# A change to a kernel

A Trainium2 kernel in Tile for eight cores. Each change is traced through the code before it is run; then its result is given, and at the end why.

## The inputs

From the reference program:

~~~python
kernel_name = 'mk_seq_preln_d1_jaxref_r4_28f100'
_drawn_inputs = setup_float32
def setup_float32(seed: int=0):
    np.random.seed(seed)
    _w = jnp.asarray
    def _L0_attn_setup():
        import jax, jax.numpy as jnp
        import numpy as np
        D = 512
        EPS = 1e-05
        def _hgrn_scan(a, b):
            def comb(c1, c2):
                a1, b1 = c1
                a2, b2 = c2
                return (a1 * a2, b1 * a2 + b2)
            _, h = jax.lax.associative_scan(comb, (a, b), axis=1)
            return h
        key = jax.random.key(0)
        ks = jax.random.split(key, 6)
        B, T = (4, 1024)
        gain = 2 ** (-2.5)
        scale = gain * np.sqrt(6.0 / (D + D))
        def w(k):
            return jax.random.uniform(k, (D, D), jnp.float32, -scale, scale)
        return {'hidden_states': jax.random.normal(ks[0], (B, T, D), jnp.float32), 'Wi': w(ks[1]), 'Wf': w(ks[2]), 'Wg': w(ks[3]), 'Wo': w(ks[4]), 'g_norm_weight': jnp.ones((D,), jnp.float32)}
    _L0_attn_in = _L0_attn_setup()
    def _L0_ffn_setup():
        import jax, jax.numpy as jnp
        import numpy as np
        B_, S_, H_, O_ = (4, 512, 512, 512)
        E_, R_ = (8, 16)
        LORA_ALPHA = 16.0
        key = jax.random.key(0)
        ks = jax.random.split(key, 5)
        x = jax.random.normal(ks[0], (B_, S_, H_), dtype=jnp.float32)
        W = jax.random.normal(ks[1], (O_, H_), dtype=jnp.float32) * 0.02
        gate_w = jax.random.normal(ks[2], (E_, H_), dtype=jnp.float32) * 0.02
        A = jax.random.normal(ks[3], (E_, R_, H_), dtype=jnp.float32) * 0.02
        B = jax.random.normal(ks[4], (E_, O_, R_), dtype=jnp.float32) * 0.02
        return {'x': x, 'W': W, 'gate_w': gate_w, 'A': A, 'B': B}
    _L0_ffn_in = _L0_ffn_setup()
    _d = {'L0_attn_hidden_states': _L0_attn_in['hidden_states'], 'L0_attn_Wi': _L0_attn_in['Wi'], 'L0_attn_Wf': _L0_attn_in['Wf'], 'L0_attn_Wg': _L0_attn_in['Wg'], 'L0_attn_Wo': _L0_attn_in['Wo'], 'L0_attn_g_norm_weight': _L0_attn_in['g_norm_weight'], 'L0_ffn_W': _L0_ffn_in['W'], 'L0_ffn_gate_w': _L0_ffn_in['gate_w'], 'L0_ffn_A': _L0_ffn_in['A'], 'L0_ffn_B': _L0_ffn_in['B']}
    _x0 = _d['L0_attn_hidden_states']
    _d['L0_attn_hidden_states'] = jax.random.normal(jax.random.fold_in(jax.random.key(0), 1), (2, 2048, 512), dtype=_x0.dtype)
    del _x0
    return _d
def setup_float32(seed=0):
    import zlib
    import numpy as np
    out = dict(_drawn_inputs(seed))
    spreads = {'L0_attn_g_norm_weight': (1.0, 0.6)}
    factors = {'L0_attn_Wf': 4.79}
    for name, (base, spread) in spreads.items():
        noise = np.random.default_rng([zlib.crc32(name.encode()), seed]).standard_normal(out[name].shape)
        drawn = base * np.exp(spread * noise) if base else spread * noise
        out[name] = jnp.asarray(drawn.astype(out[name].dtype))
    for name, factor in factors.items():
        out[name] = (out[name] * factor).astype(out[name].dtype)
    return out
def setup_inputs():
    return {k: jnp.asarray(v).astype(jnp.bfloat16) for k, v in setup_float32(0).items()}
~~~

## The kernel

This version passes the check below.

~~~python
import contextlib
import concourse.bass as bass
import concourse.tile as tile
from concourse import mybir
from concourse.libnrt import PhysicalAddress, get_dma_mask_from_physical, logical_to_physical_core_id
from concourse.kernels.custom_comms.operand import DstId, remote_transfer
from concourse.masks import make_identity
BF = mybir.dt.bfloat16
F32 = mybir.dt.float32
U32 = mybir.dt.uint32
ALU = mybir.AluOpType
ACT = mybir.ActivationFunctionType
AX = mybir.AxisListType
ENG = mybir.EngineType
NT = 4
EPS = 1e-5
COLS = [[(0, 256), (256, 512)], [(0, 512)], [(0, 512)], [(0, 512)]]
NP = sum(len(c) for c in COLS)
def input_shard_spec():
    return {"L0_attn_hidden_states": ("core_a", ("core_b", "hbm"), None)}
def _peer(arm, rank):
    root = arm.logical - arm.logical % 8
    ph = logical_to_physical_core_id(root + rank, arm.node_id_4 & 1, trn_type="TRN2")
    pa = PhysicalAddress.from_phys(ph, node_id=arm.node_id_4)
    return pa, get_dma_mask_from_physical(arm.pa.phys, ph)
def kernel(tc, ins, outs):
    nc = tc.nc
    x = ins["L0_attn_hidden_states"]
    out = outs[0]
    ov = out.rearrange("b (c t p) d -> p (b c) t d", c=4, t=NT, p=128)
    kview = lambda w: w.rearrange("(k p) e -> p k e", p=128)
    with (
        tc.tile_pool(name="sb", bufs=1) as sb,
        tc.tile_pool(name="pm", bufs=4, space=bass.MemoryType.PSUM) as pm,
        tc.tile_pool(name="pt", bufs=2, space=bass.MemoryType.PSUM) as pt,
        tc.tile_pool(name="pq", bufs=2, space=bass.MemoryType.PSUM) as pq,
        contextlib.ExitStack() as man,
    ):
        man.enter_context(tc.manual_schedule(engines={ENG.PE, ENG.Activation, ENG.DVE, ENG.Pool, ENG.SP}))
        xt = [sb.tile([128, 512], BF, name=f"xt{t}") for t in range(NT)]
        W = {n: sb.tile([128, 4, 512], BF, name=n) for n in ("wf", "wi", "wg", "wo")}
        gn = sb.tile([128, 4], BF, name="gn")
        aw = sb.tile([128, 512], BF, name="aw")
        gw = sb.tile([8, 512], BF, name="gw")
        bw = sb.tile([128, 4, 8, 16], BF, name="bw")
        bv = ins["L0_ffn_B"].rearrange("e (k p) r -> k p e r", p=128)
        for i, t in enumerate((0, 2, 1, 3)):
            (nc.sync, nc.scalar)[i % 2].dma_start(out=xt[t][:], in_=x[0, t * 128:(t + 1) * 128, :])
        nc.sync.dma_start(out=W["wf"][:], in_=kview(ins["L0_attn_Wf"]))
        nc.sync.dma_start(out=W["wi"][:], in_=kview(ins["L0_attn_Wi"]))
        wT = sb.tile([128, 4, 512], BF, name="wT")
        for k in range(4):
            nc.sync.dma_start_transpose(out=wT[:, k, :], in_=ins["L0_ffn_W"][:, k * 128:(k + 1) * 128])
        nc.sync.dma_start(out=W["wg"][:], in_=kview(ins["L0_attn_Wg"]))
        nc.sync.dma_start(out=W["wo"][:], in_=kview(ins["L0_attn_Wo"]))
        nc.sync.dma_start(out=gn[:], in_=ins["L0_attn_g_norm_weight"].rearrange("(k p) -> p k", p=128))
        nc.sync.dma_start(out=aw[:], in_=ins["L0_ffn_A"].rearrange("e r h -> (e r) h"))
        nc.sync.dma_start(out=gw[:], in_=ins["L0_ffn_gate_w"][:, :])
        for k in range(4):
            nc.sync.dma_start(out=bw[:, k], in_=bv[k])
        zero = sb.tile([128, 512], BF, name="zero")
        nc.vector.memset(zero[:], 0.0)
        ident = sb.tile([128, 128], BF, name="ident")
        make_identity(nc, ident[:])
        ones = sb.tile([128, 1], BF, name="ones")
        nc.gpsimd.memset(ones[:], 1.0 / 512.0)
        onesq = sb.tile([128, 128], BF, name="onesq")
        nc.gpsimd.memset(onesq[:], 1.0)
        epst = sb.tile([128, 1], F32, name="epst")
        nc.gpsimd.memset(epst[:], EPS)
        mhalf = sb.tile([128, 4], F32, name="mhalf")
        nc.gpsimd.memset(mhalf[:], -0.5)
        iota8 = sb.tile([128, 8], U32, name="iota8")
        nc.gpsimd.iota(iota8[:], [[1, 8]], base=0, channel_multiplier=0, allow_small_or_imprecise_dtypes=True)
        xs = sb.tile([128, 4, 8], F32, name="xs")
        nc.gpsimd.memset(xs[:, 0, :], 0.0)
        nc.gpsimd.memset(xs[:, 1:4, 0:4], 1.0)
        nc.gpsimd.memset(xs[:, 1:4, 4:8], 0.0)
        recv = [sb.tile([128, 7, hi - lo], BF, name=f"recv{t}_{lo}") for t in range(NT) for lo, hi in COLS[t]]
        warm = pm.tile([128, 512], F32, name="mm")
        for _ in range(9):
            nc.tensor.matmul(warm[:], zero[:, 0:128], zero[:], start=True, stop=True)
        st = {t: sb.tile([128, 6], F32, name=f"st{t}") for t in (0, 1, 3)}
        mv = {t: sb.tile([128, 2], F32, name=f"mv{t}") for t in (0, 1, 3)}
        sd = [sb.tile([128, 1], F32, name=f"sd{t}") for t in range(NT)]
        rs = [sb.tile([128, 1], F32, name=f"rs{t}") for t in range(NT)]
        xn = [sb.tile([128, 512], BF, name=f"xn{t}") for t in range(NT)]
        xnT = [sb.tile([128, 4, 256], BF, name=f"xnT{h}") for h in range(2)]
        junk = sb.tile([128, 512], BF, name="junk")
        sum2 = sb.tile([128, 1], F32, name="sum2")
        ssq2 = sb.tile([128, 1], F32, name="ssq2")
        nm2 = sb.tile([128, 1], F32, name="nmx")
        def bn(t):
            nc.vector.bn_stats(st[t][:], xt[t][:])
        def agg(t):
            nc.vector.bn_aggr(mv[t][:], st[t][:])
        def std(t):
            nc.scalar.activation(sd[t][:], mv[t][:, 1:2], ACT.Sqrt, bias=epst[:])
        def norm(t):
            if t == 2:
                nc.vector.tensor_scalar(xn[t][:], xt[t][:], nm2[:], rs[t][:], ALU.add, ALU.mult)
            else:
                nc.vector.tensor_scalar(xn[t][:], xt[t][:], mv[t][:, 0:1], rs[t][:], ALU.subtract, ALU.mult)
        def tr1(t, eng):
            tp = pt.tile([128, 4, 128], BF, name="tp")
            for k in range(4):
                nc.tensor.transpose(tp[:, k, :], xn[t][:, k * 128:(k + 1) * 128], ident[:])
            for _ in range(2):
                nc.tensor.matmul(warm[:], zero[:, 0:128], zero[:], start=True, stop=True)
            eng(xnT[t // 2][:, :, (t % 2) * 128:(t % 2) * 128 + 128], tp[:])
        dum = sb.tile([128, 2], F32, name="dum")
        nc.scalar.activation(dum[:, 0:1], epst[:], ACT.Sqrt)
        nc.scalar.activation(junk[:], xt[2][:], ACT.Identity, accum_out=sum2[:])
        bn(0)
        agg(0)
        std(0)
        bn(1)
        nc.vector.tensor_scalar(nm2[:], sum2[:], -1.0 / 512.0, None, ALU.mult)
        nc.scalar.activation(junk[:], xt[2][:], ACT.Square, bias=nm2[:], accum_out=ssq2[:])
        bn(3)
        nc.vector.reciprocal(rs[0][:], sd[0][:])
        agg(1)
        agg(3)
        norm(0)
        std(1)
        std(3)
        nc.scalar.activation(sd[2][:], ssq2[:], ACT.Sqrt, bias=epst[:], scale=1.0 / 512.0)
        nc.vector.reciprocal(rs[1][:], sd[1][:])
        nc.vector.reciprocal(rs[3][:], sd[3][:])
        norm(1)
        nc.vector.reciprocal(rs[2][:], sd[2][:])
        tr1(0, nc.scalar.copy)
        tr1(1, nc.scalar.copy)
        norm(3)
        norm(2)
        nc.scalar.activation(dum[:, 1:2], epst[:], ACT.Silu)
        tr1(3, nc.vector.tensor_copy)
        tr1(2, nc.vector.tensor_copy)
        gnf = sb.tile([128, 4], F32, name="gnf")
        with tc.collective(
            replica_groups=[list(range(8))], shared_outs=[xs[:]] + [r[:] for r in recv], sems=1 + NP
        ) as cc:
            aa = sb.tile([128, 4, 512], F32, name="aa")
            na = sb.tile([128, 4, 512], BF, name="na")
            pp = sb.tile([128, 4, 512], F32, name="pp")
            hh = sb.tile([128, 4, 512], F32, name="hh")
            bb = sb.tile([128, 4, 512], BF, name="bb")
            si = sb.tile([128, 4, 512], BF, name="si")
            sg = sb.tile([128, 4, 512], BF, name="sg")
            st8 = sb.tile([128, 8], F32, name="st8")
            wos = sb.tile([128, 4, 512], BF, name="wos")
            def proj_half(ps, w, e, h):
                for k in range(4):
                    nc.tensor.matmul(ps[:, h * 256:h * 256 + 256], w[:, k, e * 128:(e + 1) * 128], xnT[h][:, k, :],
                                     start=k == 0, stop=k == 3)
            th = sb.tile([128, 4, 512], F32, name="thf")
            fps, ips = {}, {}
            def alloc(e):
                fps[e] = pm.tile([128, 512], F32, name="mm")
                ips[e] = pm.tile([128, 512], F32, name="mm")
            def fgate(e):
                nc.scalar.activation(th[:, e, :], fps[e][:], ACT.Tanh, scale=0.5)
                nc.scalar.activation(aa[:, e, :], th[:, e, :], ACT.Copy, scale=0.5, bias=0.5)
                nc.gpsimd.tensor_scalar(na[:, e, :], th[:, e, :], -0.5, 0.5, ALU.mult, ALU.add)
            def igate(e):
                nc.scalar.activation(si[:, e, :], ips[e][:], ACT.Silu)
            def pscan(e):
                nc.vector.tensor_tensor_scan(pp[:, e, :], aa[:, e, :], zero[:], 1.0, ALU.mult, ALU.add)
            def hscan(e, eng):
                eng.tensor_tensor(bb[:, e, :], si[:, e, :], na[:, e, :], ALU.mult)
                nc.vector.tensor_tensor_scan(hh[:, e, :], aa[:, e, :], bb[:, e, :], 0.0, ALU.mult, ALU.add)
            alloc(0)
            alloc(1)
            proj_half(fps[0], W["wf"], 0, 0)
            proj_half(fps[1], W["wf"], 1, 0)
            proj_half(fps[0], W["wf"], 0, 1)
            proj_half(ips[0], W["wi"], 0, 0)
            proj_half(ips[0], W["wi"], 0, 1)
            proj_half(fps[1], W["wf"], 1, 1)
            proj_half(ips[1], W["wi"], 1, 0)
            proj_half(ips[1], W["wi"], 1, 1)
            for e in range(4):
                if e >= 2:
                    alloc(e)
                    for h in range(2):
                        proj_half(fps[e], W["wf"], e, h)
                    for h in range(2):
                        proj_half(ips[e], W["wi"], e, h)
                fgate(e)
                igate(e)
                if e < 3:
                    pscan(e)
                hscan(e, nc.gpsimd)
                if e == 2:
                    nc.vector.tensor_copy(st8[:, 0:3].unsqueeze(2), pp[:, 0:3, 511:512])
                if e == 0:
                    nc.vector.tensor_copy(gnf[:], gn[:])
            q1 = sb.tile([128, 256], F32, name="q1")
            q2 = sb.tile([128, 128], F32, name="q2")
            q3 = sb.tile([128, 64], F32, name="q3")
            nc.gpsimd.tensor_tensor(q1[:], aa[:, 3, 0:256], aa[:, 3, 256:512], ALU.mult)
            nc.gpsimd.tensor_tensor(q2[:], q1[:, 0:128], q1[:, 128:256], ALU.mult)
            nc.gpsimd.tensor_tensor(q3[:], q2[:, 0:64], q2[:, 64:128], ALU.mult)
            nc.vector.tensor_copy(st8[:, 4:8].unsqueeze(2), hh[:, :, 511:512])
            nc.vector.tensor_reduce(st8[:, 3:4], q3[:], axis=AX.X, op=ALU.mult)
            for arm in tc.SwitchCoreId([ENG.Pool]):
                rank = arm.logical % 8
                c = rank % 4
                if c < 3:
                    tr = []
                    for i, dst in enumerate(range(rank + 1, rank - c + 4)):
                        pa, _ = _peer(arm, dst)
                        tr.append(remote_transfer(
                            dst_ids=[DstId(rid=pa.rid, pnc=pa.pnc)], dma_engine_mask=0x1F << (5 * i),
                            remote_sem=cc.sems[0].sem, src=st8[:], dst=xs[:, 1 + c, :]))
                    cc.remote_dma_fused(tr)
                else:
                    cc.wait_entry_barrier(synchronizes=[xs[:]])
                if c > 0:
                    cc.wait_inc(cc.sems[0], 5 * c, acquire=[xs[:]])
            pscan(3)
            gps = [pm.tile([128, 512], F32, name="mm") for e in range(4)]
            def gproj(h):
                for e in range(4):
                    proj_half(gps[e], W["wg"], e, h)
                    nc.scalar.activation(sg[:, e, h * 256:h * 256 + 256], gps[e][:, h * 256:h * 256 + 256], ACT.Silu)
            for k in range(4):
                nc.gpsimd.tensor_scalar(wos[:, k, :], W["wo"][:, k, :], gnf[:, k:k + 1], 1.0, ALU.mult, ALU.mult)
            gproj(0)
            agT = sb.tile([128, 4, 136], BF, name="agT")
            tp = pt.tile([128, 4, 136], BF, name="tp")
            for k in range(4):
                nc.tensor.transpose(tp[:, k, 0:128], aw[:, k * 128:(k + 1) * 128], ident[:])
                nc.tensor.transpose(tp[:, k, 128:136], gw[:, k * 128:(k + 1) * 128], ident[0:8, 0:8])
            nc.scalar.copy(agT[:], tp[:])
            bT = sb.tile([128, 512], BF, name="bT")
            tp = pt.tile([128, 4, 128], BF, name="tp")
            for o in range(4):
                nc.tensor.transpose(tp[:, o, :], bw[:, o].rearrange("p e r -> p (e r)"), ident[:])
            nc.scalar.activation(bT[:], tp[:].rearrange("p o q -> p (o q)"), ACT.Copy, scale=8.0)
            gproj(1)
            hin = sb.tile([128, 4, 4], F32, name="hin")
            for e in range(4):
                nc.vector.tensor_tensor_scan(hin[:, e, :], xs[:, :, e], xs[:, :, 4 + e], 0.0, ALU.mult, ALU.add)
            ob = sb.tile([128, NT, 4, 128], BF, name="ob")
            osq = sb.tile([128, NT, 4, 128], BF, name="osq")
            uu = sb.tile([128, NT, 4, 128], BF, name="uu")
            small = {}
            def sm(n, t, w=1, dt=F32):
                if (n, t) not in small:
                    small[n, t] = sb.tile([128, w], dt, name=f"{n}{t}")
                return small[n, t]
            big = {}
            def bg(n, t, shape, dt=BF):
                if (n, t) not in big:
                    big[n, t] = sb.tile(shape, dt, name=f"{n}{t}")
                return big[n, t]
            acc, hl, fo, ssp, tpx, hpx = {}, {}, {}, {}, {}, {}
            V, S, P, T = nc.vector, nc.scalar, nc.gpsimd, nc.tensor
            tsl = lambda t: slice(t * 128, t * 128 + 128)
            def o(t, es=range(4)):
                for e in es:
                    V.scalar_tensor_tensor(ob[:, t, e, :], pp[:, e, tsl(t)], hin[:, e, 3:4], hh[:, e, tsl(t)], ALU.mult, ALU.add)
            def sq(t, es=range(4)):
                for e in es:
                    S.activation(osq[:, t, e, :], ob[:, t, e, :], ACT.Square)
            def u(t):
                V.tensor_tensor(uu[:, t], ob[:, t], sg[:, :, tsl(t)], ALU.mult)
            def wo(t):
                acc[t] = pm.tile([128, 512], F32, name="mm")
                for e in range(4):
                    T.matmul(acc[t][:], uu[:, t, e, :], wos[:, e, :], start=e == 0, stop=e == 3)
            def ssm(t):
                ssp[t] = pq.tile([128, 1], F32, name="hl")
                for e in range(4):
                    T.matmul(ssp[t][:], osq[:, t, e, :], ones[:], start=e == 0, stop=e == 3)
            def sse(t):
                V.tensor_scalar(sm("sse", t)[:], ssp[t][:], EPS, None, ALU.add)
            def rpow(t):
                P.tensor_tensor(sm("r", t)[:], sm("sse", t)[:], mhalf[:, 0:1], ALU.pow)
            def x1f(t):
                V.scalar_tensor_tensor(bg("x1", t, [128, 512])[:], acc[t][:], sm("r", t)[:], xt[t][:], ALU.mult, ALU.add,
                                       accum_out=sm("s1", t)[:])
            def dg(t):
                V.tensor_scalar(bg("dg", t, [128, 128])[:], ident[:], sm("s1", t)[:], -1.0 / 512.0, ALU.mult, ALU.mult)
            def nm(t):
                V.tensor_scalar(sm("nm", t)[:], sm("s1", t)[:], -1.0 / 512.0, None, ALU.mult)
            def vsq(t):
                S.activation(bg("sqj", t, [128, 512])[:], bg("x1", t, [128, 512])[:], ACT.Square, bias=sm("nm", t)[:],
                             accum_out=sm("vq", t)[:])
            def vpow(t):
                P.tensor_scalar(sm("v2", t)[:], sm("vq", t)[:], 1.0 / 512.0, EPS, ALU.mult, ALU.add)
                P.tensor_tensor(sm("rs2", t)[:], sm("v2", t)[:], mhalf[:, 0:1], ALU.pow)
            def tr(t):
                x1 = bg("x1", t, [128, 512])
                tpx[t] = pt.tile([128, 4, 128], F32, name="tp")
                for k in range(4):
                    T.matmul(tpx[t][:, k, :], x1[:, k * 128:(k + 1) * 128], ident[:], start=k == 0, stop=False)
            def trc(t):
                T.matmul(tpx[t][:], onesq[:], bg("dg", t, [128, 128])[:].unsqueeze(1).to_broadcast([128, 4, 128]),
                         start=False, stop=True)
            def xtv(t):
                S.copy(bg("xT", t, [128, 4, 128])[:], tpx[t][:])
            def hlm(t):
                hl[t] = pq.tile([128, 136], F32, name="hl")
                for k in range(4):
                    T.matmul(hl[t][:], bg("xT", t, [128, 4, 128])[:, k, :], agT[:, k, :], start=k == 0, stop=k == 3)
            def wm_(t):
                fo[t] = pm.tile([128, 512], F32, name="mm")
                for k in range(4):
                    T.matmul(fo[t][:], bg("xT", t, [128, 4, 128])[:, k, :], wT[:, k, :], start=k == 0, stop=False)
            def g1(t):
                V.max(sm("m8", t, 8)[:], hl[t][:, 128:136])
            def g2(t):
                V.tensor_scalar(sm("nb", t)[:], sm("m8", t, 8)[:, 0:1], sm("m8", t, 8)[:, 1:2], -0.5, ALU.add, ALU.mult)
                V.max_index(sm("ix", t, 8, U32)[:], sm("m8", t, 8)[:], hl[t][:, 128:136])
            def g3(t):
                V.tensor_tensor(sm("nbr", t)[:], sm("nb", t)[:], sm("rs2", t)[:], ALU.mult)
            def tanh(t):
                S.activation(sm("th", t, 8)[:], hl[t][:, 128:136], ACT.Tanh, bias=sm("nbr", t)[:], scale=sm("rs2", t)[:])
            def g4(t):
                V.tensor_tensor(
                    bg("kk", t, [128, 2, 8], F32)[:], iota8[:].unsqueeze(1).to_broadcast([128, 2, 8]),
                    sm("ix", t, 8, U32)[:, 0:2].unsqueeze(2).to_broadcast([128, 2, 8]), ALU.is_equal)
            def g5(t):
                kk = bg("kk", t, [128, 2, 8], F32)
                V.tensor_tensor(sm("k2", t, 8)[:], kk[:, 0, :], kk[:, 1, :], ALU.add)
            def g6(t):
                V.scalar_tensor_tensor(sm("wm", t, 8)[:], sm("th", t, 8)[:], 1.0, sm("k2", t, 8)[:], ALU.add, ALU.mult)
            def g7(t):
                V.tensor_tensor(
                    bg("hw", t, [128, 8, 16])[:], hl[t][:, 0:128].rearrange("p (e r) -> p e r", r=16),
                    sm("wm", t, 8)[:].unsqueeze(2).to_broadcast([128, 8, 16]), ALU.mult)
            def hpm(t):
                hpx[t] = pt.tile([128, 128], BF, name="tp")
                T.transpose(hpx[t][:], bg("hw", t, [128, 8, 16])[:].rearrange("p e r -> p (e r)"), ident[:])
            def htv(t):
                S.copy(bg("hT", t, [128, 128])[:], hpx[t][:])
            def bm(t):
                T.matmul(fo[t][:], bg("hT", t, [128, 128])[:], bT[:], start=False, stop=True)
            def fin(t, i=0):
                lo, hi = COLS[t][i]
                n = sum(len(COLS[j]) for j in range(t)) + i
                ot = bg("ot", n, [128, hi - lo])
                V.scalar_tensor_tensor(ot[:], fo[t][:, lo:hi], sm("rs2", t)[:], bg("x1", t, [128, 512])[:, lo:hi], ALU.mult, ALU.add)
                for arm in tc.SwitchCoreId([ENG.Pool, ENG.SP]):
                    rank = arm.logical % 8
                    if rank == 0:
                        nc.sync.dma_start(out=ov[:, 0, t, lo:hi], in_=ot[:])
                        cc.wait_entry_barrier(synchronizes=[recv[n][:]])
                        cc.wait_inc(cc.sems[1 + n], 3 * 16 + 4 * 8, acquire=[recv[n][:]])
                        nc.sync.dma_start(out=ov[:, 1:8, t, lo:hi], in_=recv[n][:])
                    else:
                        pa, mask = _peer(arm, 0)
                        cc.remote_dma(recv[n][:, rank - 1, :], ot[:], remote_sem=cc.sems[1 + n],
                                      pid=pa.pnc, routing_id=pa.rid, dma_engine_mask=mask)
            man.close()
            o(0)
            sq(0)
            u(0)
            ssm(0)
            wo(0)
            sse(0)
            rpow(0)
            o(1)
            u(1)
            sq(1)
            ssm(1)
            wo(1)
            x1f(0)
            dg(0)
            nm(0)
            vsq(0)
            vpow(0)
            tr(0)
            trc(0)
            sse(1)
            rpow(1)
            xtv(0)
            hlm(0)
            wm_(0)
            o(2)
            x1f(1)
            sq(2)
            tr(1)
            g1(0)
            dg(1)
            trc(1)
            g2(0)
            nm(1)
            g3(0)
            tanh(0)
            g4(0)
            u(2)
            g5(0)
            g6(0)
            g7(0)
            hpm(0)
            xtv(1)
            htv(0)
            vsq(1)
            vpow(1)
            hlm(1)
            bm(0)
            ssm(2)
            o(3, [0, 1])
            g1(1)
            g2(1)
            fin(0, 0)
            if len(COLS[0]) > 1:
                fin(0, 1)
            wo(2)
            wm_(1)
            sse(2)
            rpow(2)
            g3(1)
            tanh(1)
            g4(1)
            o(3, [2])
            g5(1)
            o(3, [3])
            sq(3)
            g6(1)
            g7(1)
            hpm(1)
            htv(1)
            x1f(2)
            dg(2)
            nm(2)
            u(3)
            tr(2)
            trc(2)
            bm(1)
            xtv(2)
            vsq(2)
            vpow(2)
            ssm(3)
            wo(3)
            fin(1)
            sse(3)
            rpow(3)
            hlm(2)
            wm_(2)
            x1f(3)
            g1(2)
            dg(3)
            g2(2)
            nm(3)
            g3(2)
            tanh(2)
            tr(3)
            trc(3)
            g4(2)
            g5(2)
            xtv(3)
            g6(2)
            g7(2)
            hpm(2)
            htv(2)
            vsq(3)
            vpow(3)
            bm(2)
            hlm(3)
            wm_(3)
            fin(2)
            g1(3)
            g2(3)
            g3(3)
            tanh(3)
            g4(3)
            g5(3)
            g6(3)
            g7(3)
            hpm(3)
            htv(3)
            bm(3)
            fin(3)
~~~

## The check

Each version is built for the chip and then run in the instruction-level simulator with its race detector on. The run must end, and the outputs must be finite and agree with the reference within bounds. A version can fail by a data race, a semaphore race, a deadlock, NaN or inf, wrong values, a read of memory that it has not written, or a refusal by the build. The simulator fills memory that was never written with NaN and refuses most reads of bytes that still belong to an earlier tile. Tile gives a tile its slot at its first write; tiles of one tag take their slots in the order in which the code first writes them, while other ready work may be reordered; a deadlock over slots is found when the kernel is built.

## Change 1, to the kernel above

~~~diff
--- before.py
+++ after.py
@@ -14,8 +14,7 @@
 ENG = mybir.EngineType
 NT = 4
 EPS = 1e-5
-COLS = [[(0, 256), (256, 512)], [(0, 512)], [(0, 512)], [(0, 512)]]
-NP = sum(len(c) for c in COLS)
+NP = 2 * NT
 def input_shard_spec():
     return {"L0_attn_hidden_states": ("core_a", ("core_b", "hbm"), None)}
 def _peer(arm, rank):
@@ -65,7 +64,7 @@
         ones = sb.tile([128, 1], BF, name="ones")
         nc.gpsimd.memset(ones[:], 1.0 / 512.0)
         onesq = sb.tile([128, 128], BF, name="onesq")
-        nc.gpsimd.memset(onesq[:], 1.0)
+        nc.gpsimd.memset(onesq[:], -1.0 / 512.0)
         epst = sb.tile([128, 1], F32, name="epst")
         nc.gpsimd.memset(epst[:], EPS)
         mhalf = sb.tile([128, 4], F32, name="mhalf")
@@ -76,7 +75,7 @@
         nc.gpsimd.memset(xs[:, 0, :], 0.0)
         nc.gpsimd.memset(xs[:, 1:4, 0:4], 1.0)
         nc.gpsimd.memset(xs[:, 1:4, 4:8], 0.0)
-        recv = [sb.tile([128, 7, hi - lo], BF, name=f"recv{t}_{lo}") for t in range(NT) for lo, hi in COLS[t]]
+        recv = [sb.tile([128, 7, 256], BF, name=f"recv{n}") for n in range(NP)]
         warm = pm.tile([128, 512], F32, name="mm")
         for _ in range(9):
             nc.tensor.matmul(warm[:], zero[:, 0:128], zero[:], start=True, stop=True)
@@ -105,8 +104,6 @@
             tp = pt.tile([128, 4, 128], BF, name="tp")
             for k in range(4):
                 nc.tensor.transpose(tp[:, k, :], xn[t][:, k * 128:(k + 1) * 128], ident[:])
-            for _ in range(2):
-                nc.tensor.matmul(warm[:], zero[:, 0:128], zero[:], start=True, stop=True)
             eng(xnT[t // 2][:, :, (t % 2) * 128:(t % 2) * 128 + 128], tp[:])
         dum = sb.tile([128, 2], F32, name="dum")
         nc.scalar.activation(dum[:, 0:1], epst[:], ACT.Sqrt)
@@ -190,19 +187,17 @@
                 igate(e)
                 if e < 3:
                     pscan(e)
-                hscan(e, nc.gpsimd)
+                hscan(e, nc.vector if e == 0 else nc.gpsimd)
                 if e == 2:
                     nc.vector.tensor_copy(st8[:, 0:3].unsqueeze(2), pp[:, 0:3, 511:512])
                 if e == 0:
                     nc.vector.tensor_copy(gnf[:], gn[:])
             q1 = sb.tile([128, 256], F32, name="q1")
             q2 = sb.tile([128, 128], F32, name="q2")
-            q3 = sb.tile([128, 64], F32, name="q3")
             nc.gpsimd.tensor_tensor(q1[:], aa[:, 3, 0:256], aa[:, 3, 256:512], ALU.mult)
             nc.gpsimd.tensor_tensor(q2[:], q1[:, 0:128], q1[:, 128:256], ALU.mult)
-            nc.gpsimd.tensor_tensor(q3[:], q2[:, 0:64], q2[:, 64:128], ALU.mult)
             nc.vector.tensor_copy(st8[:, 4:8].unsqueeze(2), hh[:, :, 511:512])
-            nc.vector.tensor_reduce(st8[:, 3:4], q3[:], axis=AX.X, op=ALU.mult)
+            nc.vector.tensor_reduce(st8[:, 3:4], q2[:], axis=AX.X, op=ALU.mult)
             for arm in tc.SwitchCoreId([ENG.Pool]):
                 rank = arm.logical % 8
                 c = rank % 4
@@ -258,14 +253,19 @@
             acc, hl, fo, ssp, tpx, hpx = {}, {}, {}, {}, {}, {}
             V, S, P, T = nc.vector, nc.scalar, nc.gpsimd, nc.tensor
             tsl = lambda t: slice(t * 128, t * 128 + 128)
-            def o(t, es=range(4)):
+            def o(t, n, es):
+                sl = slice(t * 128, (t + n) * 128)
                 for e in es:
-                    V.scalar_tensor_tensor(ob[:, t, e, :], pp[:, e, tsl(t)], hin[:, e, 3:4], hh[:, e, tsl(t)], ALU.mult, ALU.add)
-            def sq(t, es=range(4)):
+                    V.scalar_tensor_tensor(
+                        ob[:, t:t + n, e, :], pp[:, e, sl].rearrange("p (n q) -> p n q", n=n), hin[:, e, 3:4],
+                        hh[:, e, sl].rearrange("p (n q) -> p n q", n=n), ALU.mult, ALU.add)
+            def sq(t, es):
                 for e in es:
                     S.activation(osq[:, t, e, :], ob[:, t, e, :], ACT.Square)
+            def sqa(t, n):
+                S.activation(osq[:, t:t + n], ob[:, t:t + n], ACT.Square)
             def u(t):
-                V.tensor_tensor(uu[:, t], ob[:, t], sg[:, :, tsl(t)], ALU.mult)
+                (P if t in () else V).tensor_tensor(uu[:, t], ob[:, t], sg[:, :, tsl(t)], ALU.mult)
             def wo(t):
                 acc[t] = pm.tile([128, 512], F32, name="mm")
                 for e in range(4):
@@ -282,14 +282,19 @@
                 V.scalar_tensor_tensor(bg("x1", t, [128, 512])[:], acc[t][:], sm("r", t)[:], xt[t][:], ALU.mult, ALU.add,
                                        accum_out=sm("s1", t)[:])
             def dg(t):
-                V.tensor_scalar(bg("dg", t, [128, 128])[:], ident[:], sm("s1", t)[:], -1.0 / 512.0, ALU.mult, ALU.mult)
-            def nm(t):
-                V.tensor_scalar(sm("nm", t)[:], sm("s1", t)[:], -1.0 / 512.0, None, ALU.mult)
+                d, s1 = bg("dg", t, [128, 128])[:], sm("s1", t)[:]
+                eng = ['V', 'V', 'V', 'V'][t]
+                if eng == "S":
+                    S.activation(d, ident[:], ACT.Copy, scale=s1)
+                elif eng == "V":
+                    V.tensor_scalar(d, ident[:], s1, None, ALU.mult)
+                else:
+                    P.tensor_scalar(d, ident[:], s1, 1.0, ALU.mult, ALU.mult)
             def vsq(t):
-                S.activation(bg("sqj", t, [128, 512])[:], bg("x1", t, [128, 512])[:], ACT.Square, bias=sm("nm", t)[:],
-                             accum_out=sm("vq", t)[:])
+                S.activation(bg("sqj", t, [128, 512])[:], bg("x1", t, [128, 512])[:], ACT.Square, bias=sm("s1", t)[:],
+                             scale=-512.0, accum_out=sm("vq", t)[:])
             def vpow(t):
-                P.tensor_scalar(sm("v2", t)[:], sm("vq", t)[:], 1.0 / 512.0, EPS, ALU.mult, ALU.add)
+                P.tensor_scalar(sm("v2", t)[:], sm("vq", t)[:], 1.0 / 512.0 ** 3, EPS, ALU.mult, ALU.add)
                 P.tensor_tensor(sm("rs2", t)[:], sm("v2", t)[:], mhalf[:, 0:1], ALU.pow)
             def tr(t):
                 x1 = bg("x1", t, [128, 512])
@@ -311,20 +316,21 @@
                     T.matmul(fo[t][:], bg("xT", t, [128, 4, 128])[:, k, :], wT[:, k, :], start=k == 0, stop=False)
             def g1(t):
                 V.max(sm("m8", t, 8)[:], hl[t][:, 128:136])
-            def g2(t):
+            def g2a(t):
                 V.tensor_scalar(sm("nb", t)[:], sm("m8", t, 8)[:, 0:1], sm("m8", t, 8)[:, 1:2], -0.5, ALU.add, ALU.mult)
+            def g2b(t):
                 V.max_index(sm("ix", t, 8, U32)[:], sm("m8", t, 8)[:], hl[t][:, 128:136])
             def g3(t):
-                V.tensor_tensor(sm("nbr", t)[:], sm("nb", t)[:], sm("rs2", t)[:], ALU.mult)
+                P.tensor_tensor(sm("nbr", t)[:], sm("nb", t)[:], sm("rs2", t)[:], ALU.mult)
             def tanh(t):
                 S.activation(sm("th", t, 8)[:], hl[t][:, 128:136], ACT.Tanh, bias=sm("nbr", t)[:], scale=sm("rs2", t)[:])
             def g4(t):
-                V.tensor_tensor(
+                (P if t in (1, 2, 3) else V).tensor_tensor(
                     bg("kk", t, [128, 2, 8], F32)[:], iota8[:].unsqueeze(1).to_broadcast([128, 2, 8]),
                     sm("ix", t, 8, U32)[:, 0:2].unsqueeze(2).to_broadcast([128, 2, 8]), ALU.is_equal)
             def g5(t):
                 kk = bg("kk", t, [128, 2, 8], F32)
-                V.tensor_tensor(sm("k2", t, 8)[:], kk[:, 0, :], kk[:, 1, :], ALU.add)
+                (P if t in (1, 2, 3) else V).tensor_tensor(sm("k2", t, 8)[:], kk[:, 0, :], kk[:, 1, :], ALU.add)
             def g6(t):
                 V.scalar_tensor_tensor(sm("wm", t, 8)[:], sm("th", t, 8)[:], 1.0, sm("k2", t, 8)[:], ALU.add, ALU.mult)
             def g7(t):
@@ -338,140 +344,161 @@
                 S.copy(bg("hT", t, [128, 128])[:], hpx[t][:])
             def bm(t):
                 T.matmul(fo[t][:], bg("hT", t, [128, 128])[:], bT[:], start=False, stop=True)
-            def fin(t, i=0):
-                lo, hi = COLS[t][i]
-                n = sum(len(COLS[j]) for j in range(t)) + i
-                ot = bg("ot", n, [128, hi - lo])
-                V.scalar_tensor_tensor(ot[:], fo[t][:, lo:hi], sm("rs2", t)[:], bg("x1", t, [128, 512])[:, lo:hi], ALU.mult, ALU.add)
+            ots = {}
+            def fin(t, i):
+                lo, hi = (i * 256, i * 256 + 256) if t in (0,) else (0, 512)
+                if t not in ots:
+                    ots[t] = sb.tile([128, 2, 256], BF, name=f"ot{t}")
+                dst = ots[t][:, i, :] if t in (0,) else ots[t][:].rearrange("p a b -> p (a b)")
+                V.scalar_tensor_tensor(dst, fo[t][:, lo:hi], sm("rs2", t)[:], bg("x1", t, [128, 512])[:, lo:hi], ALU.mult, ALU.add)
+            def snd(t, i):
+                ot = ots[t]
+                halves = [i] if t in (0,) else [0, 1]
                 for arm in tc.SwitchCoreId([ENG.Pool, ENG.SP]):
                     rank = arm.logical % 8
                     if rank == 0:
-                        nc.sync.dma_start(out=ov[:, 0, t, lo:hi], in_=ot[:])
-                        cc.wait_entry_barrier(synchronizes=[recv[n][:]])
-                        cc.wait_inc(cc.sems[1 + n], 3 * 16 + 4 * 8, acquire=[recv[n][:]])
-                        nc.sync.dma_start(out=ov[:, 1:8, t, lo:hi], in_=recv[n][:])
+                        for h in halves:
+                            nc.sync.dma_start(out=ov[:, 0, t, h * 256:h * 256 + 256], in_=ot[:, h, :])
+                        for h in halves:
+                            n = 2 * t + h
+                            cc.wait_entry_barrier(synchronizes=[recv[n][:]])
+                            cc.wait_inc(cc.sems[1 + n], 3 * 16 + 4 * 8, acquire=[recv[n][:]])
+                            nc.sync.dma_start(out=ov[:, 1:8, t, h * 256:h * 256 + 256], in_=recv[n][:])
                     else:
                         pa, mask = _peer(arm, 0)
-                        cc.remote_dma(recv[n][:, rank - 1, :], ot[:], remote_sem=cc.sems[1 + n],
-                                      pid=pa.pnc, routing_id=pa.rid, dma_engine_mask=mask)
-            man.close()
-            o(0)
-            sq(0)
+                        for h in halves:
+                            n = 2 * t + h
+                            cc.remote_dma(recv[n][:, rank - 1, :], ot[:, h, :], remote_sem=cc.sems[1 + n],
+                                          pid=pa.pnc, routing_id=pa.rid, dma_engine_mask=mask)
+            o(0,1,[2])
+            o(0,1,[3])
+            sq(0,[2])
+            sq(0,[3])
+            o(0,1,[0])
+            o(0,1,[1])
             u(0)
+            sq(0,[0])
+            sq(0,[1])
             ssm(0)
             wo(0)
+            o(1,2,[3])
             sse(0)
+            o(1,2,[2])
+            o(1,2,[0])
+            o(1,2,[1])
             rpow(0)
-            o(1)
+            x1f(0)
+            tr(0)
+            dg(0)
+            trc(0)
             u(1)
-            sq(1)
+            sqa(1,2)
+            u(2)
+            o(3,1,[3])
             ssm(1)
+            vsq(0)
+            xtv(0)
             wo(1)
-            x1f(0)
-            dg(0)
-            nm(0)
-            vsq(0)
+            sse(1)
+            o(3,1,[0])
+            hlm(0)
+            o(3,1,[1])
+            o(3,1,[2])
             vpow(0)
-            tr(0)
-            trc(0)
-            sse(1)
+            ssm(2)
             rpow(1)
-            xtv(0)
-            hlm(0)
-            wm_(0)
-            o(2)
+            g1(0)
+            sse(2)
+            g2b(0)
+            g2a(0)
+            g3(0)
+            rpow(2)
+            g4(0)
             x1f(1)
-            sq(2)
-            tr(1)
-            g1(0)
-            dg(1)
-            trc(1)
-            g2(0)
-            nm(1)
-            g3(0)
+            sqa(3,1)
+            g5(0)
             tanh(0)
-            g4(0)
-            u(2)
-            g5(0)
+            wo(2)
             g6(0)
             g7(0)
+            wm_(0)
             hpm(0)
+            vsq(1)
+            dg(1)
+            tr(1)
+            x1f(2)
+            vpow(1)
+            dg(2)
+            trc(1)
+            htv(0)
+            ssm(3)
+            u(3)
             xtv(1)
-            htv(0)
-            vsq(1)
-            vpow(1)
+            bm(0)
+            fin(0,0)
+            tr(2)
+            sse(3)
+            trc(2)
             hlm(1)
-            bm(0)
-            ssm(2)
-            o(3, [0, 1])
             g1(1)
-            g2(1)
-            fin(0, 0)
-            if len(COLS[0]) > 1:
-                fin(0, 1)
-            wo(2)
+            vsq(2)
+            g2a(1)
+            xtv(2)
+            snd(0,0)
+            g2b(1)
+            fin(0,1)
+            g3(1)
+            wo(3)
+            g4(1)
+            g5(1)
+            tanh(1)
+            g6(1)
             wm_(1)
-            sse(2)
-            rpow(2)
-            g3(1)
-            tanh(1)
-            g4(1)
-            o(3, [2])
-            g5(1)
-            o(3, [3])
-            sq(3)
-            g6(1)
             g7(1)
             hpm(1)
             htv(1)
-            x1f(2)
-            dg(2)
-            nm(2)
-            u(3)
-            tr(2)
-            trc(2)
-            bm(1)
-            xtv(2)
-            vsq(2)
-            vpow(2)
-            ssm(3)
-            wo(3)
-            fin(1)
-            sse(3)
             rpow(3)
             hlm(2)
-            wm_(2)
+            snd(0,1)
             x1f(3)
             g1(2)
             dg(3)
-            g2(2)
-            nm(3)
+            g2b(2)
+            bm(1)
+            vpow(2)
+            g2a(2)
             g3(2)
+            tr(3)
+            g4(2)
+            vsq(3)
+            trc(3)
             tanh(2)
-            tr(3)
-            trc(3)
-            g4(2)
+            fin(1,0)
             g5(2)
             xtv(3)
+            wm_(2)
             g6(2)
+            snd(1,0)
             g7(2)
             hpm(2)
             htv(2)
-            vsq(3)
+            hlm(3)
             vpow(3)
             bm(2)
-            hlm(3)
+            g1(3)
+            g2a(3)
             wm_(3)
-            fin(2)
-            g1(3)
-            g2(3)
+            g2b(3)
             g3(3)
+            g4(3)
             tanh(3)
-            g4(3)
             g5(3)
+            fin(2,0)
             g6(3)
             g7(3)
             hpm(3)
             htv(3)
             bm(3)
-            fin(3)
+            fin(3,0)
+            snd(2,0)
+            snd(3,0)
~~~

### Trace

1. Hunks in order.
 - `NP = 2 * NT` replaces the `COLS` count: 5 pieces become 8, so `sems=1 + NP` goes from 6 to 9.
 - `onesq` holds -1/512 instead of 1.
 - `recv` is eight tiles [128, 7, 256].
 - The two `warm` matmuls leave `tr1`.
 - `hscan(0)` multiplies on DVE.
 - `q3` goes; the reduce reads `q2`.
 - `o`, `sq`, `sqa` take spans of t.
 - `dg` drops its factor, `nm` goes, and `vsq`/`vpow` are rescaled.
 - `g2` splits in two; `g3`, and `g4`/`g5` for t=1..3, move to Pool.
 - `fin` splits into `fin` and `snd`, with `ots`.
 - `man.close()` goes and the tail is reordered, so manual order covers the tail. Tags "mm" (4), "tp" (2) and "hl" (2) are affected.

2. Numeric rescaling. `trc` multiplies `onesq` by `dg`. Formerly the product was 1 · bf16(-s1/512); now it is (-1/512) · bf16(s1). 1/512 is a power of two, so bf16 holds it exactly and the rounding is equivalent. Only `trc` uses `onesq`. `vsq` gives (s1 - 512·x1)² = 512²(mean - x1)². Its sum divided by 512³ is the variance, as `1.0 / 512.0 ** 3` has it. `sqj` is bf16, whose range easily holds 262144 times a squared deviation. `sm("nm", t)` has no remaining reader. The values agree.

3. Gate product. `q1` pairs columns j and j+256, `q2` pairs j and j+128 of that, and `tensor_reduce` multiplies all 128. All 512 factors appear once. `st8[:, 3:4]` is still written before the exchange reads `st8`.

4. Spans. `o(1,2,[e])` writes `ob[:, 1:3, e, :]`, [128, 2, 128], from columns 128..383 of `pp` and `hh` rearranged to [128, 2, 128]. `o(0,1,..)` and `o(3,1,..)` give [128, 1, 128] on every operand. Coverage: t=0 gets e=2,3,0,1; the pair 1,2 gets 3,2,0,1; t=3 gets 3,0,1,2. `sq(0,..)` runs after each matching e. `sqa(1,2)` and `sqa(3,1)` follow all four `o` calls of their spans. `ssm(1)`, `ssm(2)` and `ssm(3)` come after those. No unwritten square is read.

5. With manual order over the tail, does any tile's first write precede the release of its slot in code order? Tag "mm": after `gps` 0..3, the first writes are acc0, acc1, acc2, fo0, acc3, fo1, fo2, fo3.
 - The first four take the `gps` slots, whose last readers are in `gproj(1)`, earlier.
 - acc3 (`wo(3)`) needs acc0, read last by `x1f(0)`, earlier.
 - fo1 needs acc1: `x1f(1)`, earlier. fo2 needs acc2: `x1f(2)`, earlier.
 - fo3 needs fo0: `fin(0,1)`, well before `wm_(3)`.
 No cycle forms.

6. Tag "hl": ssp0, ssp1, hl0, ssp2, ssp3, hl1, hl2, hl3. hl0 needs `sse(0)` and ssp2 needs `sse(1)`; both precede. ssp3 needs `sse(2)`. hl1 needs hl0 done, and `tanh(0)` and `g7(0)` stand before `hlm(1)`. hl2 needs `sse(3)`, and hl3 needs `g7(1)`. All stand earlier.

7. Tag "tp": tpx0, hpx0, tpx1, tpx2, hpx1, tpx3, hpx2, hpx3, after the `agT`/`bT` tiles. tpx1 needs `xtv(0)`, and tpx2 needs `htv(0)`, which stands before `tr(2)`. hpx1 needs `xtv(1)`, tpx3 needs `xtv(2)`, hpx2 needs `htv(1)`, and hpx3 needs `xtv(3)`. Each stands earlier. The bank count is unchanged at 4+2+2 = 8.

8. Removed `warm` matmuls: `warm` now ends after nine matmuls. ips1, the fifth "mm" tile, takes its slot sooner, and nothing reads `warm`.

9. Reads against writes for the reordered small steps. `g3(0)` needs nb (`g2a(0)`) and rs2 (`vpow(0)`), both above. For t=1, `g2a`, `g2b` and `vpow(1)` precede `g3(1)`, `g4(1)` and `tanh(1)`. For t=2, `vpow(2)` and `g2a(2)` precede `g3(2)`. For t=3, `vpow(3)` and `g2a(3)` precede `g3(3)`. `x1f(1)` follows `rpow(1)`, `x1f(2)` follows `rpow(2)`, and `x1f(3)` follows `rpow(3)` and `wo(3)`. `trc(t)` always follows `dg(t)` and `tr(t)`. `bm(t)` follows `wm_(t)` and `htv(t)`: for t=1 it is `wm_(1)`, `htv(1)`, `bm(1)`; for t=3 `wm_(3)`, `htv(3)`, `bm(3)`.

10. Moves to Pool. `g3` reads nb and rs2, and `g4`/`g5` read `iota8`, ix and kk. All lie in SBUF; the Trainium skill's PSUM page bars GpSimd only from PSUM. The `hl` reads stay on DVE and ScalarE. Index comparisons of 0..7 are exact in fp32. `g5` reads on each partition what `g4` wrote on that same partition, so no other Q7 core's output is involved; Tile adds the waits from DVE and towards it.

11. Accumulation groups. tpx: four matmuls to disjoint columns, the first with `start`, then `trc` adding. Other groups interleave, such as `ssm` or `hpm`, but in other tiles and therefore other banks. No foreign clear reaches either.

12. Sends. `fin(0,0)` writes `ots[0][:, 0, :]`; `snd(0,0)` sends h=0, n=0. `fin(0,1)` precedes `snd(0,1)`, n=1. For t=1..3, `fin(t,0)` writes all 512 columns through "p (a b)", and `snd` sends n=2t and 2t+1, up to n=7. `cc.sems[1 + n]` reaches index 8 of 9. Each index gets one send from each of seven ranks, for 3·16 + 4·8 = 80. The base used the same total for [128, 256] and 512-wide pieces. Each semaphore has one wait value.

13. Can rank 0 hang, its Pool now held in order at `snd(0,0)` before `g3(1)`? The other ranks reach their `snd` calls needing only the earlier `xs` exchange; rank 0 sends its `st8` there before any `snd`. No rank waits for rank 0's later Pool work, so 80 arrives and Pool continues. SP's output copy of `recv[n]` is ordered by `acquire=[recv[n][:]]`. `ov` pieces are disjoint column halves.

14. Closing order. `man` is now closed by its `with` item after the collective exits and before the pools do. How the builder treats a collective's exit under manual order is not printed. Space: `recv` is 8·7·256·2 = 28672 bytes as before, and ot totals 4096 bytes as before.

15. No fault was found. The riskiest change is the tail under fixed order with Pool blocked in `snd`; the code order of releases in steps 5 to 7, and the per-piece `cc.sems[1 + n]` wait fed by ranks independent of rank 0, close it. The forecast is a pass, with residual doubt about builder rules for the new Pool comparisons and manual order around `SwitchCoreId`.

Verdict before the run: it passes the check (chance of passing: 84 in 100).

### Result

The version was refused by the build.

~~~text
AssertionError: tensor_tensor on nc.gpsimd: is_equal with in0 dt.uint32, in1 dt.uint32 and out dt.float32 has no Pool-engine datapath: with a floating-point out the Pool engine runs only pow, or add, subtract and mult on floating-point inputs (neuron-cc: NCC_IBIR766 "the Pool engine only supports pow/add/subtract/mult for float TensorTensor", or NCC_IXCG966 / NCC_IXCG083 when in0 is a 32- or 64-bit integer); use nc.vector.tensor_tensor
~~~

## Trying a fix

The message refuses a `tensor_tensor` on `nc.gpsimd`: `is_equal` with two uint32 inputs and a float32 output. Only `g4` does that: it compares `iota8` (U32) with `ix` (U32) into `kk`, an F32 tile. The change replaced its `V.tensor_tensor(` by `(P if t in (1, 2, 3) else V).tensor_tensor(`, so the first call to reach Pool is `g4(1)`; `g4(0)` stays on DVE. With a floating-point output, Pool's `tensor_tensor` runs only pow, or add, subtract and mult on floating-point inputs. A repair can put the comparison on an engine that has it. DVE ran this same call in the base. Retyping `kk` would be no safe cure, because the message does not vouch for integer comparisons on Pool. The moved `g3` (F32 mult) and `g5` (F32 add) fit the stated rule and stay on Pool.

~~~diff
--- before.py
+++ after.py
@@ -326,5 +326,5 @@
                 S.activation(sm("th", t, 8)[:], hl[t][:, 128:136], ACT.Tanh, bias=sm("nbr", t)[:], scale=sm("rs2", t)[:])
             def g4(t):
-                (P if t in (1, 2, 3) else V).tensor_tensor(
+                V.tensor_tensor(
                     bg("kk", t, [128, 2, 8], F32)[:], iota8[:].unsqueeze(1).to_broadcast([128, 2, 8]),
                     sm("ix", t, 8, U32)[:, 0:2].unsqueeze(2).to_broadcast([128, 2, 8]), ALU.is_equal)
~~~

All four comparisons now use the DVE form that the base already built. `g2b(t)` precedes `g4(t)` on DVE, and `g5(t)` on Pool precedes `g6(t)`, so the extra crossing between engines adds no cycle. Tiles, slots and semaphore totals stay as they were. The remaining risk is a second fault that the early refusal hid, most likely in the manual order around `snd` or the late close of `man`. A pass is likely. Chance of passing: 87 in 100.

The patched version passed the check.

The run confirms the cause: with `g4` back on DVE the version builds and passes, though it was not run on a chip. The patch cures the fault for the check and gives up only Pool's `g4` for t=1..3. The forecast's "the extra crossing between engines" is false: DVE to Pool and back was already there, and the first handover only moves from before `g4` to after it. No other printed place needs mending.

## Why change 1 failed

The deciding rule comes from the build's message: a `tensor_tensor` operation has to exist on Pool for the dtypes of its inputs and output together, and a `tensor_tensor` comparison into floating point does not. Before the change the literal `V.tensor_tensor(` protected these lines, since every t went to DVE. Nothing in the operands' memory or values is at fault.

On a chip. The build refuses this version, so no program exists and nothing reaches a chip.

The trace in hindsight. Step 10 went wrong. It took up the move of `g4` to Pool and closed it with the memory rule, that the operands lie in SBUF, and with "Index comparisons of 0..7 are exact in fp32". That Pool can run this comparison at all was assumed. Step 15 did name "builder rules for the new Pool comparisons" as a doubt, but left it unresolved.

The other printed Pool `tensor_tensor` calls use mult, add or pow with floating-point operands. `g4` was the only comparison moved there, so no earlier passing line vouched for it.

Step 13 was also false where it took the count wait in `snd(0,0)` to hold rank 0's Pool until 80 arrives, and step 15 repeated this as "Pool blocked in `snd`". `cc.wait_inc` executes nothing by default and holds no engine; this core's later accesses to the buffer in `acquire=` wait for the count. Step 1 was false in a detail that decides nothing: `sq(t, es)` takes a single t, and only `o` and `sqa` take spans.

To carry over. When a `tensor_tensor` moves to Pool, check the operation together with the dtypes of both inputs and the output against what that engine runs: a uint32 `is_equal` into float32 is refused, while float32 add and mult are accepted. SBUF placement alone does not make it legal.
